# A change to a kernel

A Trainium2 kernel in raw Bass. Each change is traced through the code before it is run; then its result is given, and at the end why.

## The inputs

From the reference program:

~~~python
kernel_name = 'mk_vit_tower_postln_d2_tok_img256_r4_44db8b'
~~~

The reference program's inputs, by name, type and shape:

~~~text
x: float32 [32, 64, 64, 2]
L0_tok_t: float32 [64]
L0_tok_mean_t: float32 [32, 64, 2]
L0_tok_gamma_t: float32 [32, 64, 1]
L0_attn_W_in: float32 [256, 64]
L0_attn_W_xproj: float32 [48, 128]
L0_attn_W_dt: float32 [128, 16]
L0_attn_b_dt: float32 [128]
L0_attn_A_log_f: float32 [128, 16]
L0_attn_A_log_b: float32 [128, 16]
L0_attn_D_f: float32 [128]
L0_attn_D_b: float32 [128]
L0_attn_W_global: float32 [256, 256]
L0_attn_b_global: float32 [256]
L0_attn_W_gate: float32 [256, 256]
L0_attn_b_gate: float32 [256]
L0_attn_W_out: float32 [64, 256]
L0_ffn_route_id: int32 [64]
L0_ffn_Wi: float32 [128, 64]
L0_ffn_bi: float32 [128]
L0_ffn_Wr: float32 [2, 16, 128, 128]
L0_ffn_br: float32 [2, 16, 128]
L0_ffn_Ws: float32 [2, 1, 128, 128]
L0_ffn_bs: float32 [2, 1, 128]
L0_ffn_Wo: float32 [64, 128]
L0_ffn_bo: float32 [64]
L1_attn_Wq: float32 [64, 64]
L1_attn_Wk: float32 [64, 64]
L1_attn_Wv: float32 [64, 64]
L1_ffn_gate_w: float32 [64, 16]
L1_ffn_gate_b: float32 [16]
L1_ffn_w1: float32 [16, 64, 128]
L1_ffn_b1: float32 [16, 128]
L1_ffn_w2: float32 [16, 128, 64]
L1_ffn_b2: float32 [16, 64]
L1_ffn_gamma: float32 [64]
L1_ffn_beta: float32 [64]
~~~

## The kernel

This version passes the check below. Parts that the changes do not touch are left out, as marked.

~~~python
from contextlib import ExitStack
import math
import numpy as np
import concourse.bass as bass
from concourse import mybir
F32 = mybir.dt.float32
F32R = mybir.dt.float32r
BF16 = mybir.dt.bfloat16
I32 = mybir.dt.int32
U32 = mybir.dt.uint32
ALU = mybir.AluOpType
ACT = mybir.ActivationFunctionType
AX_X = mybir.AxisListType.X
P = 128
B, L, D = 32, 64, 64
TOK = B * L
TILES = TOK // P
BANK = 512
CHUNKS = TOK // BANK
C = 32
FEAT = 4
DI, NS, DR = 128, 16, 16
HALF = TOK // 2
HB = B // 2
NL, E, HID = 2, 16, 128
GROUPS = 64
GT = TOK // GROUPS
EPS = 1e-5
LN_ROW = 2.0 ** -10
LN_SCALE = LN_ROW ** 2
LN_CLAMP = 2.0 ** 70
LN_OVERFLOW = 2.0 ** 128 * LN_SCALE
OBS_W, SA, SC = 1500.0, 20.0, 90.0
CENTERS = ((5.0, 6.0), (-5.0, -6.0))
LOG_2PI = float(np.log(2.0 * np.pi))
def bass_vit_tower(nc, t, out):
    ctx = ExitStack()
    with ctx:
        sems = {}
        def sem(name):
            if name not in sems:
                sems[name] = ctx.enter_context(nc.semaphore(name))
            return sems[name]
        def sb(name, shape, dt=F32):
            return ctx.enter_context(nc.sbuf_tensor(name, shape, dt))
        ident = sb("ident", [P, P])
        cvec = sb("cvec", [P, 5])
        tmask = sb("tmask", [P, 16])
        gam = sb("gam", [P, 4, C])
        mx = sb("mx", [P, 4, C])
        my = sb("my", [P, 4, C])
# ... lines 52 to 84 left out
        tiny = sb("tiny", [P, 128 + 8])
        coefs = sb("coefs", [P, 2, 4 * C])
        stats = sb("stats", [P, 4, TILES])
        finite = sb("finite", [P, TILES])
        h = sb("h", [P, TILES, D])
        centered = sb("centered", [P, TILES, D])
        with nc.sbuf_tensor("featT", [P, 2, 4, P], F32R) as featT:
            pass
        squares = sb("squares", [P, TILES, D])
        arena = sb("arena", [P, 21 * 1024 + 256])
        K = 1024
        def view(at, shape, parts=P):
            n = int(np.prod(shape))
            v = arena[0:parts, at:at + n]
            if len(shape) == 2:
                v = v.rearrange("p (a b) -> p a b", a=shape[0])
            if len(shape) == 3:
                v = v.rearrange("p (a b c) -> p a b c", a=shape[0], b=shape[1])
            return v
        xin = view(0, [TILES, L, 2])
        feat = view(2 * K, [2, D, FEAT])
        parts = view(2 * K + 512, [2, 4, 2 * D])
        shifted = view(4 * K, [2, 32, C])
        logmax = view(6 * K, [TILES, D])
        expsum = view(7 * K, [TILES, D])
        obstacle = view(8 * K, [TILES, D])
        dx2 = view(9 * K, [2, 2, 2 * D])
        dy2 = view(9 * K + 512, [2, 2, 2 * D])
        below = view(10 * K, [2, 2, 2 * D])
        soft = view(10 * K + 512, [2, 2, 2 * D])
        V = view(14 * K, [TILES, D])
        xysq = centered[:].rearrange("p t d -> p (t d)")[:, 0:4 * D].rearrange("p (j t k) -> p j t k", j=2, k=2)
        table = view(15 * K, [NL, E, HID])
        VT = view(15 * K, [TOK], D)
# ... lines 119 to 156 left out
        with nc.sbuf_tensor("blockdiag", [P, 2, 4, 16, C], F32R) as blockdiag:
            pass
        with nc.sbuf_tensor("scanbufs", [P, 4, HALF], F32) as scanbufs:
# ... lines 160 to 163 left out
        with nc.sbuf_tensor("wsel", [HID, NL, GROUPS, HID], F32) as wsel:
# ... lines 165 to 168 left out
        ps = ctx.enter_context(nc.psum_tensor("ps", [P, 8, BANK], F32))
        def banks(a, b, parts=P):
            return ps[0:parts, a:b, :].rearrange("p b n -> p (b n)")
        def rows(bank):
            return banks(bank, bank + 2).rearrange("p (t d) -> p t d", d=D)
        block = ctx.enter_context(nc.Block())
        @block.sync
        def _(sp):
            def load(dst, name, group):
                sp.dma_start(dst, t[name]).then_inc(sem(group), 16)
            load(xin, "x", "x_loaded")
            load(gam[:], "gam", "coef_loaded")
            load(mx[:], "mx", "coef_loaded")
            load(my[:], "my", "coef_loaded")
            load(cvec[:], "cvec", "coef_loaded")
            load(tmask[:], "tmask", "coef_loaded")
            load(ident[:], "ident", "ident_loaded")
# ... lines 186 to 217 left out
            load(iota16[:], "iota16", "moe_loaded")
            sp.wait_ge(sem("routes_loaded"), 16)
            sp.wait_ge(sem("table_ready"), NL)
            with sp.register("route") as reg:
                with sp.Fori(0, GROUPS) as g:
# ... lines 223 to 227 left out
            sp.wait_ge(sem("y_done"), 4)
            load(w1[0:D], "w1", "moe_loaded")
            load(w1[D:P], "w1", "moe_loaded")
            sp.wait_ge(sem("final_ready"), 1)
            sp.dma_start(out.rearrange("(t p) d -> p t d", p=P), h[:]).then_inc(sem("stored"), 16)
            sp.wait_ge(sem("stored"), 16)
        @block.gpsimd
        def _(pool):
            step = [0]
            def link(ins):
                step[0] += 1
                ins.then_inc(sem("pool_step"), 1)
                pool.wait_ge(sem("pool_step"), step[0])
            pool.memset(feat[:, :, :, 3:4], 1.0).then_inc(sem("feat_const"), 1)
            pool.wait_ge(sem("x_loaded"), 16)
            pool.wait_ge(sem("feat_const"), 1)
            with pool.Fori(0, TILES // 2) as i:
                def build(j):
                    src = xin[:, bass.ds(i * 2 + j, 1), :, :].rearrange("p a t k -> p (a t) k")
                    pool.tensor_tensor(xysq[:, j], src, src, ALU.mult).then_inc(sem("pool_squared"), 1)
                    pool.wait_ge(sem("pool_squared"), i * 2 + j + 1)
                    pool.tensor_tensor(feat[:, j, :, 0:1], xysq[:, j, :, 0:1], xysq[:, j, :, 1:2],
                                       ALU.add).then_inc(sem("feat_built"), 1)
                    pool.tensor_copy(feat[:, j, :, 1:3], src).then_inc(sem("feat_built"), 1)
                def low(j):
                    pool.wait_ge(sem("high_ready"), i * 2 + j + 1)
                    pool.tensor_tensor(parts[:, j, :, D:2 * D], feat[:, j].rearrange("p t f -> p (t f)")
                                       .rearrange("p (q r) -> p q r", q=4), parts[:, j, :, 0:D],
                                       ALU.subtract).then_inc(sem("low_ready"), 1)
                    pool.wait_ge(sem("low_ready"), i * 2 + j + 1)
                build(0)
                build(1)
                low(0)
                low(1)
                w = dx2[:, 0].rearrange("p k n -> p (k n)")
                dd = dy2[:, 0].rearrange("p k n -> p (k n)")
                bl = below[:, 0].rearrange("p k n -> p (k n)")
                sf = soft[:, 0].rearrange("p k n -> p (k n)")
                pool.wait_ge(sem("obs_squared"), i * 4 + 4)
                pool.nop(nofuse=True)
                pool.tensor_scalar(w, w, SA, None, ALU.mult).then_inc(sem("obs_step"), 1)
                pool.wait_ge(sem("obs_step"), i * 3 + 1)
                pool.tensor_tensor(dd, w, dd, ALU.add).then_inc(sem("obs_d"), 1)
                pool.wait_ge(sem("obs_d"), i + 1)
                pool.nop(nofuse=True)
                pool.tensor_scalar(bl, dd, -SC, 0.0, ALU.add, ALU.min).then_inc(sem("obs_step"), 1)
                pool.wait_ge(sem("obs_step"), i * 3 + 2)
                pool.wait_ge(sem("obs_ln"), i + 1)
                pool.tensor_tensor(sf, sf, bl, ALU.subtract).then_inc(sem("obs_step"), 1)
                pool.wait_ge(sem("obs_step"), i * 3 + 3)
                pool.tensor_tensor(obstacle[:, bass.ds(i * 2, 2), :].rearrange("p a t -> p (a t)"), soft[:, 0, 0, :],
                                   soft[:, 0, 1, :], ALU.add).then_inc(sem("obs_done"), 1)
                pool.wait_ge(sem("obs_done"), i + 1)
            pool.wait_ge(sem("mamba_loaded"), 7 * 16)
            pool.tensor_copy(sel[:], sel32[:].unsqueeze(2).broadcast_to([96, 32, P])).then_inc(sem("sel_ready"), 1)
            for half in range(2):
                with pool.Fori(0, NS // 2) as n2:
                    for j in range(2):
                        pool.wait_ge(sem("B_copied"), n2 * 2 + (half * NS + j + 1))
                        for d in range(2):
                            pool.wait_ge(sem(f"scanned{d}"), n2 * 2 + (half * NS + j + 1))
                        pool.tensor_tensor(dBu[j], Bcopy[j], du[:, half * HALF:(half + 1) * HALF], ALU.mult)\
                            .then_inc(sem("dBu_ready"), 1)
# ... lines 291 to 301 left out
        def _(act):
            def layernorm_part(n):
                act.wait_ge(sem("centered"), n)
                act.activation(squares[:], squares[:] if n == 1 else centered[:], ACT.Square, scale=LN_ROW)\
                   .then_inc(sem("squared"), 1)
                act.wait_ge(sem("varsum"), n)
                act.activation(stats[:, 3, :], stats[:, 2, :], ACT.Sqrt, bias=cvec[:, 4:5],
                               scale=1.0 / D).then_inc(sem("rooted"), 1)
            act.preload_act_table_set("natural_log_exp_and_others")
            act.wait_ge(sem("coef_loaded"), 5 * 16)
            act.activation(tiny[:, 0:4 * C], gam[:].rearrange("p a b -> p (a b)"), ACT.Ln)\
               .then_inc(sem("lng_ready"), 1)
            act.wait_ge(sem("coefs_ready"), 1)
            act.activation(coefs[:, 1, :].bitcast(F32R), coefs[:, 0, :], ACT.Copy).then_inc(sem("coefs_high"), 1)
            act.wait_ge(sem("x_loaded"), 16)
            act.wait_ge(sem("centers_ready"), 1)
            with act.Fori(0, TILES // 2) as i:
                for k in range(2):
                    for a, dst in enumerate((dx2, dy2)):
                        at = 128 + 2 * k + a
                        act.activation(dst[:, 0, k, :].rearrange("p (a t) -> p a t", a=2),
                                       xin[:, bass.ds(i * 2, 2), :, a], ACT.Square,
                                       bias=tiny[:, at:at + 1]).then_inc(sem("obs_squared"), 1)
                for j in range(2):
                    act.wait_ge(sem("feat_built"), (i * 2 + j) * 2 + 2)
                    act.wait_ge(sem("parts_free"), i * 2 + j + 1)
                    act.activation(parts[:, j, :, 0:D].bitcast(F32R), feat[:, j].rearrange("p t f -> p (t f)")
                                   .rearrange("p (q r) -> p q r", q=4), ACT.Copy).then_inc(sem("high_ready"), 1)
                for j in range(2):
                    act.wait_ge(sem("feat_turned"), i * 2 + j + 1)
                    act.wait_ge(sem("featT_free"), i * 2 + j + 1)
                    act.activation(featT[:, j], ps[:, 4 + j, :].rearrange("p (a n) -> p a n", a=4),
                                   ACT.Copy).then_inc(sem("featT_ready"), 1)
                    for g in range(2):
                        act.wait_ge(sem("shifted"), (i * 2 + j) * 2 + (g + 1 + 2))
                        act.activation(shifted[:, g], shifted[:, g], ACT.Exp).then_inc(sem("exp_ready"), 1)
                    if j == 0:
                        sf = soft[:, 0].rearrange("p k n -> p (k n)")
                        act.wait_ge(sem("obs_d"), i + 1)
                        act.activation(sf, dy2[:, 0].rearrange("p k n -> p (k n)"), ACT.Abs, bias=tiny[:, 132:133])\
                           .then_inc(sem("obs_e"), 1)
                        act.wait_ge(sem("obs_e"), i * 2 + 1)
                        act.activation(sf, sf, ACT.Exp, scale=-1.0).then_inc(sem("obs_e"), 1)
                        act.wait_ge(sem("obs_e"), i * 2 + 2)
                        act.activation(sf, sf, ACT.Ln, bias=1.0).then_inc(sem("obs_ln"), 1)
                act.wait_ge(sem("obs_done"), i + 1)
            act.wait_ge(sem("expsum_ready"), 2 * TILES)
            act.activation(expsum, expsum, ACT.Ln).then_inc(sem("lnsum_ready"), 1)
            act.wait_ge(sem("V_turned"), 1)
            act.wait_ge(sem("routed_loaded"), NL * GROUPS * 16)
            act.activation(VT[:, 0:HALF], banks(4, 6, D), ACT.Copy).then_inc(sem("VT_a"), 1)
            act.wait_ge(sem("mamba_loaded"), 7 * 16)
            act.activation(Aneg[:], Aneg[:], ACT.Exp).then_inc(sem("A_exp"), 1)
            for c in range(CHUNKS):
                act.wait_ge(sem("xz_done"), c + 1)
# ... lines 357 to 366 left out
            act.wait_ge(sem("sp_abs"), 1)
            act.activation(spa, spa, ACT.Exp, scale=-1.0).then_inc(sem("sp_e"), 1)
            act.wait_ge(sem("sp_e"), 1)
            act.activation(spa, spa, ACT.Ln, bias=1.0).then_inc(sem("sp_ln"), 1)
            act.wait_ge(sem("A_ready"), 1)
            act.wait_ge(sem("du_ready"), 1)
            act.wait_ge(sem("scanned0"), 2)
            act.wait_ge(sem("scanned1"), 2)
            for half in range(2):
                dl = delta[:, half * HALF:(half + 1) * HALF].rearrange("p (b l) -> p b l", l=L)
                with act.Fori(0, NS // 2) as n2:
                    for j in range(2):
                        k = half * NS + j
                        act.wait_ge(sem("Bn_ready"), n2 * 2 + (k + 1))
                        act.wait_ge(sem("dBu_ready"), n2 * 2 + (k + 1))
                        act.activation(Bcopy[j], banks(0, 2), ACT.Copy).then_inc(sem("B_copied"), 1)
                        for d in range(2):
                            act.wait_ge(sem(f"scanned{d}"), n2 * 2 + (k + 2))
# ... lines 385 to 443 left out
        def _(pe):
            def turn_rows(src, name):
                for i in range(TILES):
                    mm = pe.transpose(ps[0:D, 4 + i // 4, (i % 4) * P:(i % 4) * P + P], src[:, i, :], ident[:])
                mm.then_inc(sem(name), 1)
            pe.wait_ge(sem("ident_loaded"), 16)
            pe.nop().then_inc(sem("parts_free"), 2)
            pe.nop().then_inc(sem("featT_free"), 2)
            pe.nop().then_inc(sem("shifted"), 2)
            pe.wait_ge(sem("blockdiag_ready"), 2)
            with pe.Fori(0, TILES // 2) as i:
                for j in range(2):
                    pe.wait_ge(sem("low_ready"), i * 2 + j + 1)
                    for q in range(4):
                        mm = pe.transpose(ps[:, 4 + j, q * P:(q + 1) * P], parts[:, j, q, :], ident[:])
                    mm.then_inc(sem("feat_turned"), 1)
                    pe.wait_ge(sem("feat_turned"), i * 2 + j + 1)
                    pe.nop().then_inc(sem("parts_free"), 1)
                for j in range(2):
                    pe.wait_ge(sem("featT_ready"), i * 2 + j + 1)
                    for g in range(2):
                        pe.wait_ge(sem("shifted"), (i * 2 + j) * 2 + g + 1)
                        for b in range(2):
                            for part in range(2):
                                mm = pe.matmul(ps[:, 2 * g + b, :], featT[:, j, 2 * g + b, :],
                                               blockdiag[:, part, 2 * g + b].rearrange("p a c -> p (a c)"),
                                               start=(part == 0), stop=(part == 1))
                        mm.then_inc(sem("lp_done"), 1)
                    pe.wait_ge(sem("lp_done"), (i * 2 + j) * 2 + 2)
                    pe.nop().then_inc(sem("featT_free"), 1)
# ... lines 474 to 494 left out
            def spread(row, half, bank, name):
                for q in range(2):
                    mm = pe.matmul(ps[:, bank + q, :], sel[:, row, :],
                                   planes[:, half * HALF + q * BANK:half * HALF + (q + 1) * BANK],
                                   start=True, stop=True)
                mm.then_inc(sem(name), 1)
            def accumulate(d):
                for q in range(2):
                    mm = pe.matmul(ps[:, 4 + 2 * d + q, :], ident[:], hC[d][:, q * BANK:(q + 1) * BANK],
                                   start=False, stop=False, skip_group_check=True)
                mm.then_inc(sem(f"y_added{d}"), 1)
# ... lines 506 to 512 left out
            for half in range(2):
# ... lines 514 to 522 left out
                if half:
                    pe.wait_ge(sem("B_copied"), k)
                spread(0, half, 0, "Bn_ready")
                if half:
                    pe.wait_ge(sem("hC_ready1"), k)
                spread(NS, half, 2, "Cn_ready")
                with pe.Fori(0, NS - 1) as n:
                    pe.wait_ge(sem("B_copied"), n + k + 1)
                    spread(bass.ds(n + 1, 1), half, 0, "Bn_ready")
                    pe.wait_ge(sem("hC_ready0"), n + k + 1)
                    pe.wait_ge(sem("hC_ready1"), n + k + 1)
                    spread(bass.ds(n + NS + 1, 1), half, 2, "Cn_ready")
                    accumulate(0)
                    accumulate(1)
                pe.wait_ge(sem("hC_ready0"), k + NS)
                accumulate(0)
                pe.wait_ge(sem("hC_ready1"), k + NS)
                accumulate(1)
# ... lines 541 to 630 left out
                def first(e):
                    pe.wait_ge(sem("z_free"), c * E + e + 1)
                    for part in range(2):
                        mm = pe.matmul(ps[:, e % 4, :], w1s[:, part, e, :], xs[:, bass.ds(c * BANK, BANK)],
                                       start=(part == 0), stop=(part == 1))
                    mm.then_inc(sem("z_done"), 1)
                def second(e):
                    pe.wait_ge(sem("hr_ready"), c * E + e + 1)
                    pe.nop().then_inc(sem("z_free"), 1)
                    if e % 2 == 0:
                        pe.wait_ge(sem("pair_free"), c * (E // 2) + (e // 2 + 1))
                    for q in range(4):
                        at = (e % 2) * 256 + q * D
                        mm = pe.matmul(ps[:, 4 + (e // 2) % 2, at:at + D], hr[:, e % 4, q * P:(q + 1) * P],
                                       w2[:, e, :], start=True, stop=True)
                    mm.then_inc(sem("eo_done"), 1)
# ... lines 647 to 653 left out
        def _(dve):
            step = [0]
            def link(ins):
                step[0] += 1
                ins.then_inc(sem("dve_step"), 1)
                dve.wait_ge(sem("dve_step"), step[0])
            def event(ins, name, n):
                ins.then_inc(sem(name), 1)
                dve.wait_ge(sem(name), n)
            def over_rows(x):
                return x.unsqueeze(2).broadcast_to([P, TILES, D])
            def over_tiles(x):
                return x.unsqueeze(1).broadcast_to([P, TILES, D])
# ... lines 667 to 690 left out
            for k, cc in enumerate((-CENTERS[0][0], -CENTERS[0][1], -CENTERS[1][0], -CENTERS[1][1], -SC)):
                link(dve.memset(tiny[:, 128 + k:129 + k], cc))
            dve.memset(stats[:, 3, 0:1], 0.0).then_inc(sem("centers_ready"), 1)
            dve.wait_ge(sem("coef_loaded"), 5 * 16)
            fl = lambda x: x.rearrange("p a b -> p (a b)")
            G, MX, MY = fl(gam[:]), fl(mx[:]), fl(my[:])
            W = coefs[:, 0, :]
            T1, T2 = (fl(squares[:])[:, k * 128:(k + 1) * 128] for k in range(2))
            link(dve.tensor_scalar(W, MX, cvec[:, 1:2], cvec[:, 0:1], ALU.mult, ALU.add))
            link(dve.scalar_tensor_tensor(W, MY, cvec[:, 2:3], W, ALU.mult, ALU.add))
            link(dve.tensor_tensor(T1, MX, MX, ALU.mult))
            link(dve.tensor_tensor(T2, MY, MY, ALU.mult))
            link(dve.tensor_tensor(T1, T1, T2, ALU.add))
            link(dve.scalar_tensor_tensor(W, T1, cvec[:, 3:4], W, ALU.mult, ALU.add))
            link(dve.tensor_tensor(T1, G, G, ALU.mult))
            link(dve.reciprocal(T2, T1))
            link(dve.tensor_tensor(W, W, T2, ALU.mult))
            dve.wait_ge(sem("lng_ready"), 1)
            link(dve.tensor_scalar(T1, tiny[:, 0:4 * C], 4.0, 2.0 * LOG_2PI, ALU.mult, ALU.add))
            event(dve.scalar_tensor_tensor(W, T1, cvec[:, 3:4], W, ALU.mult, ALU.add), "coefs_ready", 1)
            dve.wait_ge(sem("coefs_high"), 1)
            link(dve.tensor_tensor(W, W, coefs[:, 1, :], ALU.subtract))
            for part in range(2):
                src = coefs[:, 1 - part, :].rearrange("p (q c) -> p q c", q=4)
                for q in range(4):
# ... lines 716 to 722 left out
            with dve.Fori(0, TILES // 2) as i:
                def shift(j, g):
                    n = j * 2 + g
                    src = banks(2 * g, 2 * g + 2).rearrange("p (t c) -> p t c", c=C)
                    m = logmax[:, bass.ds(i * 2 + j, 1), g * 32:g * 32 + 32].rearrange("p a t -> p (a t)")
                    dve.wait_ge(sem("lp_done"), i * 4 + n + 1)
                    dve.tensor_reduce(m, src, AX_X, ALU.max).then_inc(sem("max_ready"), 1)
                    dve.wait_ge(sem("max_ready"), i * 4 + (n + 1))
                    dve.tensor_tensor(shifted[:, g], src, m.unsqueeze(2).broadcast_to([P, 32, C]),
                                      ALU.subtract).then_inc(sem("shifted"), 1)
                def total(j, g):
                    dve.wait_ge(sem("exp_ready"), i * 4 + j * 2 + g + 1)
                    s = expsum[:, bass.ds(i * 2 + j, 1), g * 32:g * 32 + 32].rearrange("p a t -> p (a t)")
                    dve.tensor_reduce(s, shifted[:, g], AX_X, ALU.add).then_inc(sem("expsum_ready"), 1)
                    dve.wait_ge(sem("expsum_ready"), i * 4 + j * 2 + g + 1)
                shift(0, 0)
                shift(0, 1)
                total(0, 0)
                shift(1, 0)
                total(0, 1)
                shift(1, 1)
                total(1, 0)
                total(1, 1)
            dve.wait_ge(sem("obs_done"), TILES // 2)
            dve.wait_ge(sem("lnsum_ready"), 1)
            link(dve.tensor_tensor(logmax, logmax, expsum, ALU.add))
            link(dve.tensor_scalar(logmax, logmax, -math.log(C), None, ALU.add))
            event(dve.scalar_tensor_tensor(V, obstacle, OBS_W, logmax, ALU.mult, ALU.add), "V_ready", 1)
            dve.wait_ge(sem("V_turned"), 1)
            dve.wait_ge(sem("routed_loaded"), NL * GROUPS * 16)
            dve.tensor_copy(VT[:, HALF:TOK], banks(6, 8, D)).then_inc(sem("VT_b"), 1)
            dve.wait_ge(sem("A_exp"), 1)
# ... lines 755 to 786 left out
                        dve.wait_ge(sem("Cn_ready"), n2 * 2 + (at + 1))
# ... lines 788 to 791 left out
                        dve.wait_ge(sem("hC_ready0"), n2 * 2 + (at + 1))
                        dve.wait_ge(sem("hC_ready1"), n2 * 2 + (at + 1))
# ... lines 794 to 892 left out
def kernel(**inputs):
# ... lines 894 to 898 left out
    def by_feature(x):
        x = np.repeat(x.T.reshape(4, 16, 1, C), FEAT, axis=2).reshape(4, D, C).transpose(1, 0, 2)
        return c(np.concatenate([x, x], 0))
    def everywhere(x, parts=P):
        return c(np.broadcast_to(x, (parts, x.size)))
    f = np.arange(P) % FEAT
    cvec = np.zeros((P, 5), np.float32)
    cvec[f == 0, 0] = -0.5
    cvec[f == 1, 1] = 1.0
    cvec[f == 2, 2] = 1.0
    cvec[f == 3, 3] = -0.5
    cvec[:, 4] = EPS * LN_SCALE
    tmask = ((np.arange(P) // FEAT) % 16)[:, None] == np.arange(16)
    m, n = np.arange(P)[:, None] % L, np.arange(L)[None, :]
    arrays = {
        "x": c(a["x"].reshape(TILES, P, L, 2).transpose(1, 0, 2, 3)),
        "gam": by_feature(a["L0_tok_gamma_t"][:, :, 0]),
        "mx": by_feature(a["L0_tok_mean_t"][:, :, 0]),
        "my": by_feature(a["L0_tok_mean_t"][:, :, 1]),
# ... lines 918 to 927 left out
        "sel32": np.tile(np.eye(32, dtype=np.float32), (3, 1)),
# ... lines 929 to 956 left out
    tensors = {k: nc.dram_tensor(f"in_{k}", x.shape, _mybir.dt.from_np(x.dtype), kind="ExternalInput").ap()
               for k, x in arrays.items()}
    out = nc.dram_tensor("out_h", (TOK, D), _mybir.dt.float32, kind="ExternalOutput").ap()
# ... lines 960 to 963 left out
~~~

## The check

Each version is built for the chip and then run in the instruction-level simulator with its race detector on. The run must end, and the outputs must be finite and agree with the reference within bounds. A version can fail by a data race, a semaphore race, a deadlock, NaN or inf, wrong values, a read of memory that it has not written, or a refusal by the build. The simulator fills memory that was never written with NaN and refuses most reads of bytes that still belong to an earlier tile. The race detector takes semaphore waits and drains, with what follows from them, as order. Queue order serves between TensorE's matmuls and transposes, except in the row-tile case below; on another engine it does not order a compute instruction's write after an earlier compute instruction's read, whatever the distance. It also counts as data races, when nothing orders them, two engines on one PSUM bank and 32-partition quadrant, reads included; two matmuls from different row tiles of one tiling mode into one bank and quadrant; and two Pool instructions in which different Q7 cores both read or both write the same 16 partitions, the cores being counted from each operand's start partition. A wait on an engine's compute instruction covers its earlier compute instructions. Most reads of SBUF or PSUM bytes last written under another tensor's name are refused, padding included.

## Change 1, to the kernel above

~~~diff
--- before.py
+++ after.py
@@ -18,13 +18,18 @@
 BANK = 512
 CHUNKS = TOK // BANK
 C = 32
-FEAT = 4
+GROUP_T = 16
+TG = D // GROUP_T
+ROUND = 2 * P
+ROUNDS = TOK // ROUND
 DI, NS, DR = 128, 16, 16
 HALF = TOK // 2
 HB = B // 2
 NL, E, HID = 2, 16, 128
 GROUPS = 64
 GT = TOK // GROUPS
+COEF_LOADS = 6
+PICKS = GROUPS // (ROUNDS - 2)
 EPS = 1e-5
 LN_ROW = 2.0 ** -10
 LN_SCALE = LN_ROW ** 2
@@ -44,11 +49,13 @@
         def sb(name, shape, dt=F32):
             return ctx.enter_context(nc.sbuf_tensor(name, shape, dt))
         ident = sb("ident", [P, P])
-        cvec = sb("cvec", [P, 5])
+        cvec = sb("cvec", [P, 3])
         tmask = sb("tmask", [P, 16])
-        gam = sb("gam", [P, 4, C])
-        mx = sb("mx", [P, 4, C])
-        my = sb("my", [P, 4, C])
+        gam = sb("gam", [P, TG, C])
+        mean = sb("mean", [P, TG, C])
+        gam_t = sb("gam_t", [D, C])
+        mean_t = sb("mean_t", [D, 2, C])
+        ones3 = sb("ones3", [3, P], BF16)
         WinT = sb("WinT", [D, 2 * DI])
         WxT = sb("WxT", [DI, 48])
         WdtT = sb("WdtT", [DR, DI])
@@ -86,10 +93,10 @@
         coefs = sb("coefs", [P, 2, 4 * C])
         stats = sb("stats", [P, 4, TILES])
         finite = sb("finite", [P, TILES])
+        with nc.sbuf_tensor("features", [P, 2, TG, ROUND], F32R) as features:
+            pass
         h = sb("h", [P, TILES, D])
         centered = sb("centered", [P, TILES, D])
-        with nc.sbuf_tensor("featT", [P, 2, 4, P], F32R) as featT:
-            pass
         squares = sb("squares", [P, TILES, D])
         arena = sb("arena", [P, 21 * 1024 + 256])
         K = 1024
@@ -102,8 +109,7 @@
                 v = v.rearrange("p (a b c) -> p a b c", a=shape[0], b=shape[1])
             return v
         xin = view(0, [TILES, L, 2])
-        feat = view(2 * K, [2, D, FEAT])
-        parts = view(2 * K + 512, [2, 4, 2 * D])
+        points = view(2 * K, [2, TG, ROUND])
         shifted = view(4 * K, [2, 32, C])
         logmax = view(6 * K, [TILES, D])
         expsum = view(7 * K, [TILES, D])
@@ -113,7 +119,9 @@
         below = view(10 * K, [2, 2, 2 * D])
         soft = view(10 * K + 512, [2, 2, 2 * D])
         V = view(14 * K, [TILES, D])
-        xysq = centered[:].rearrange("p t d -> p (t d)")[:, 0:4 * D].rearrange("p (j t k) -> p j t k", j=2, k=2)
+        const_t = view(11 * K, [4, C], D)
+        const_parts = view(11 * K + 128, [3, C // 2], D).bitcast(BF16)
+        const_rows = view(12 * K, [TG, BANK // 2], 3).bitcast(BF16)
         table = view(15 * K, [NL, E, HID])
         VT = view(15 * K, [TOK], D)
         u = view(0, [TOK])
@@ -178,10 +186,13 @@
                 sp.dma_start(dst, t[name]).then_inc(sem(group), 16)
             load(xin, "x", "x_loaded")
             load(gam[:], "gam", "coef_loaded")
-            load(mx[:], "mx", "coef_loaded")
-            load(my[:], "my", "coef_loaded")
+            load(mean[:], "mean", "coef_loaded")
+            load(gam_t[:], "gam_t", "coef_loaded")
+            load(mean_t[:], "mean_t", "coef_loaded")
             load(cvec[:], "cvec", "coef_loaded")
             load(tmask[:], "tmask", "coef_loaded")
+            for j in range(2):
+                sp.dma_start(points[:, j], t["points"][j]).then_inc(sem("points_loaded"), 16)
             load(ident[:], "ident", "ident_loaded")
             load(routes[:], "routes", "routes_loaded")
             load(WinT[:], "WinT", "mamba_loaded")
@@ -219,12 +230,21 @@
             sp.wait_ge(sem("routes_loaded"), 16)
             sp.wait_ge(sem("table_ready"), NL)
             with sp.register("route") as reg:
-                with sp.Fori(0, GROUPS) as g:
+                def pick(g):
                     sp.reg_load(reg, routes[0:1, bass.ds(g, 1)])
                     e = sp.snap(reg, min_val=0, max_val=E - 1)
                     for l in range(NL):
                         sp.dma_start(wsel[:, l, bass.ds(g, 1), :], table[:, l, bass.ds(e, 1), :])\
                           .then_inc(sem("routed_loaded"), 16)
+                with sp.Fori(0, ROUNDS // 2 - 1) as i:
+                    for j in range(2):
+                        sp.wait_ge(sem("low_ready"), (i * 2 + j) * 2 + 2)
+                        sp.dma_start(points[:, j], t["points"][bass.ds(i * 2 + (j + 2), 1)]
+                                     .rearrange("a p q n -> (a p) q n")).then_inc(sem("points_loaded"), 16)
+                        with sp.Fori(0, PICKS) as g:
+                            pick(i * (2 * PICKS) + g + j * PICKS)
+                for g in range((ROUNDS - 2) * PICKS, GROUPS):
+                    pick(g)
             sp.wait_ge(sem("y_done"), 4)
             load(w1[0:D], "w1", "moe_loaded")
             load(w1[D:P], "w1", "moe_loaded")
@@ -238,46 +258,36 @@
                 step[0] += 1
                 ins.then_inc(sem("pool_step"), 1)
                 pool.wait_ge(sem("pool_step"), step[0])
-            pool.memset(feat[:, :, :, 3:4], 1.0).then_inc(sem("feat_const"), 1)
-            pool.wait_ge(sem("x_loaded"), 16)
-            pool.wait_ge(sem("feat_const"), 1)
-            with pool.Fori(0, TILES // 2) as i:
-                def build(j):
-                    src = xin[:, bass.ds(i * 2 + j, 1), :, :].rearrange("p a t k -> p (a t) k")
-                    pool.tensor_tensor(xysq[:, j], src, src, ALU.mult).then_inc(sem("pool_squared"), 1)
-                    pool.wait_ge(sem("pool_squared"), i * 2 + j + 1)
-                    pool.tensor_tensor(feat[:, j, :, 0:1], xysq[:, j, :, 0:1], xysq[:, j, :, 1:2],
-                                       ALU.add).then_inc(sem("feat_built"), 1)
-                    pool.tensor_copy(feat[:, j, :, 1:3], src).then_inc(sem("feat_built"), 1)
-                def low(j):
-                    pool.wait_ge(sem("high_ready"), i * 2 + j + 1)
-                    pool.tensor_tensor(parts[:, j, :, D:2 * D], feat[:, j].rearrange("p t f -> p (t f)")
-                                       .rearrange("p (q r) -> p q r", q=4), parts[:, j, :, 0:D],
-                                       ALU.subtract).then_inc(sem("low_ready"), 1)
-                    pool.wait_ge(sem("low_ready"), i * 2 + j + 1)
-                build(0)
-                build(1)
-                low(0)
-                low(1)
-                w = dx2[:, 0].rearrange("p k n -> p (k n)")
-                dd = dy2[:, 0].rearrange("p k n -> p (k n)")
-                bl = below[:, 0].rearrange("p k n -> p (k n)")
-                sf = soft[:, 0].rearrange("p k n -> p (k n)")
-                pool.wait_ge(sem("obs_squared"), i * 4 + 4)
+            def low(n, j):
+                pool.wait_ge(sem("high_ready"), n + 1)
+                for at in (32, 96):
+                    s = slice(at, at + 32)
+                    pool.tensor_tensor(features[s, j], points[s, j], features[s, j].bitcast(F32), ALU.subtract)\
+                        .then_inc(sem("low_ready"), 1)
+            def obstacle_part(n):
+                w, dd, bl, sf = (x[:, 0].rearrange("p k n -> p (k n)") for x in (dx2, dy2, below, soft))
+                pool.wait_ge(sem("obs_squared"), n * 4 + 4)
                 pool.nop(nofuse=True)
                 pool.tensor_scalar(w, w, SA, None, ALU.mult).then_inc(sem("obs_step"), 1)
-                pool.wait_ge(sem("obs_step"), i * 3 + 1)
+                pool.wait_ge(sem("obs_step"), n * 3 + 1)
                 pool.tensor_tensor(dd, w, dd, ALU.add).then_inc(sem("obs_d"), 1)
-                pool.wait_ge(sem("obs_d"), i + 1)
+                pool.wait_ge(sem("obs_d"), n + 1)
                 pool.nop(nofuse=True)
                 pool.tensor_scalar(bl, dd, -SC, 0.0, ALU.add, ALU.min).then_inc(sem("obs_step"), 1)
-                pool.wait_ge(sem("obs_step"), i * 3 + 2)
-                pool.wait_ge(sem("obs_ln"), i + 1)
+                pool.wait_ge(sem("obs_step"), n * 3 + 2)
+                pool.wait_ge(sem("obs_ln"), n + 1)
                 pool.tensor_tensor(sf, sf, bl, ALU.subtract).then_inc(sem("obs_step"), 1)
-                pool.wait_ge(sem("obs_step"), i * 3 + 3)
-                pool.tensor_tensor(obstacle[:, bass.ds(i * 2, 2), :].rearrange("p a t -> p (a t)"), soft[:, 0, 0, :],
+                pool.wait_ge(sem("obs_step"), n * 3 + 3)
+                pool.tensor_tensor(obstacle[:, bass.ds(n * 2, 2), :].rearrange("p a t -> p (a t)"), soft[:, 0, 0, :],
                                    soft[:, 0, 1, :], ALU.add).then_inc(sem("obs_done"), 1)
-                pool.wait_ge(sem("obs_done"), i + 1)
+            low(0, 0)
+            low(1, 1)
+            with pool.Fori(0, ROUNDS // 2 - 1) as i:
+                for j in range(2):
+                    obstacle_part(i * 2 + j)
+                    low(i * 2 + (j + 2), j)
+            for n in range(ROUNDS - 2, ROUNDS):
+                obstacle_part(n)
             pool.wait_ge(sem("mamba_loaded"), 7 * 16)
             pool.tensor_copy(sel[:], sel32[:].unsqueeze(2).broadcast_to([96, 32, P])).then_inc(sem("sel_ready"), 1)
             for half in range(2):
@@ -305,46 +315,57 @@
                 act.activation(squares[:], squares[:] if n == 1 else centered[:], ACT.Square, scale=LN_ROW)\
                    .then_inc(sem("squared"), 1)
                 act.wait_ge(sem("varsum"), n)
-                act.activation(stats[:, 3, :], stats[:, 2, :], ACT.Sqrt, bias=cvec[:, 4:5],
+                act.activation(stats[:, 3, :], stats[:, 2, :], ACT.Sqrt, bias=cvec[:, 2:3],
                                scale=1.0 / D).then_inc(sem("rooted"), 1)
             act.preload_act_table_set("natural_log_exp_and_others")
-            act.wait_ge(sem("coef_loaded"), 5 * 16)
-            act.activation(tiny[:, 0:4 * C], gam[:].rearrange("p a b -> p (a b)"), ACT.Ln)\
-               .then_inc(sem("lng_ready"), 1)
+            act.wait_ge(sem("coef_loaded"), COEF_LOADS * 16)
+            act.activation(const_t[:, 3, :], gam_t[:], ACT.Ln).then_inc(sem("lng_ready"), 1)
             act.wait_ge(sem("coefs_ready"), 1)
             act.activation(coefs[:, 1, :].bitcast(F32R), coefs[:, 0, :], ACT.Copy).then_inc(sem("coefs_high"), 1)
-            act.wait_ge(sem("x_loaded"), 16)
-            act.wait_ge(sem("centers_ready"), 1)
-            with act.Fori(0, TILES // 2) as i:
+            act.wait_ge(sem("const_ready"), 3)
+            for k in range(3):
+                act.dma_start(const_rows[k:k + 1].rearrange("a q (t c) -> a (q t) c", c=C), const_parts[:, k, :])\
+                   .then_inc(sem("const_moved"), 16)
+            def high(n, j):
+                act.wait_ge(sem("points_loaded"), n * 16 + 16)
+                act.activation(points[D:P, j], points[D:P, j], ACT.Square).then_inc(sem("points_squared"), 1)
+                act.wait_ge(sem("points_squared"), n + 1)
+                act.activation(features[:, j], points[:, j], ACT.Copy).then_inc(sem("high_ready"), 1)
+            def exponentials(n, more):
+                def exp(j, g):
+                    act.wait_ge(sem("shifted"), n * 4 + (2 * j + g + 1 + 2))
+                    act.activation(shifted[:, g], shifted[:, g], ACT.Exp).then_inc(sem("exp_ready"), 1)
+                exp(0, 0)
                 for k in range(2):
                     for a, dst in enumerate((dx2, dy2)):
                         at = 128 + 2 * k + a
                         act.activation(dst[:, 0, k, :].rearrange("p (a t) -> p a t", a=2),
-                                       xin[:, bass.ds(i * 2, 2), :, a], ACT.Square,
+                                       xin[:, bass.ds(n * 2, 2), :, a], ACT.Square,
                                        bias=tiny[:, at:at + 1]).then_inc(sem("obs_squared"), 1)
+                exp(0, 1)
+                exp(1, 0)
+                sf = soft[:, 0].rearrange("p k n -> p (k n)")
+                act.wait_ge(sem("obs_d"), n + 1)
+                act.activation(sf, dy2[:, 0].rearrange("p k n -> p (k n)"), ACT.Abs, bias=tiny[:, 132:133])\
+                   .then_inc(sem("obs_e"), 1)
+                act.wait_ge(sem("obs_e"), n * 2 + 1)
+                act.activation(sf, sf, ACT.Exp, scale=-1.0).then_inc(sem("obs_e"), 1)
+                act.wait_ge(sem("obs_e"), n * 2 + 2)
+                act.activation(sf, sf, ACT.Ln, bias=1.0).then_inc(sem("obs_ln"), 1)
+                exp(1, 1)
+                if more is not None:
+                    act.wait_ge(sem("lp_done"), n * 4 + 4)
+                    high(n + 2, more)
+                act.wait_ge(sem("obs_done"), n + 1)
+            act.wait_ge(sem("x_loaded"), 16)
+            act.wait_ge(sem("centers_ready"), 1)
+            high(0, 0)
+            high(1, 1)
+            with act.Fori(0, ROUNDS // 2 - 1) as i:
                 for j in range(2):
-                    act.wait_ge(sem("feat_built"), (i * 2 + j) * 2 + 2)
-                    act.wait_ge(sem("parts_free"), i * 2 + j + 1)
-                    act.activation(parts[:, j, :, 0:D].bitcast(F32R), feat[:, j].rearrange("p t f -> p (t f)")
-                                   .rearrange("p (q r) -> p q r", q=4), ACT.Copy).then_inc(sem("high_ready"), 1)
-                for j in range(2):
-                    act.wait_ge(sem("feat_turned"), i * 2 + j + 1)
-                    act.wait_ge(sem("featT_free"), i * 2 + j + 1)
-                    act.activation(featT[:, j], ps[:, 4 + j, :].rearrange("p (a n) -> p a n", a=4),
-                                   ACT.Copy).then_inc(sem("featT_ready"), 1)
-                    for g in range(2):
-                        act.wait_ge(sem("shifted"), (i * 2 + j) * 2 + (g + 1 + 2))
-                        act.activation(shifted[:, g], shifted[:, g], ACT.Exp).then_inc(sem("exp_ready"), 1)
-                    if j == 0:
-                        sf = soft[:, 0].rearrange("p k n -> p (k n)")
-                        act.wait_ge(sem("obs_d"), i + 1)
-                        act.activation(sf, dy2[:, 0].rearrange("p k n -> p (k n)"), ACT.Abs, bias=tiny[:, 132:133])\
-                           .then_inc(sem("obs_e"), 1)
-                        act.wait_ge(sem("obs_e"), i * 2 + 1)
-                        act.activation(sf, sf, ACT.Exp, scale=-1.0).then_inc(sem("obs_e"), 1)
-                        act.wait_ge(sem("obs_e"), i * 2 + 2)
-                        act.activation(sf, sf, ACT.Ln, bias=1.0).then_inc(sem("obs_ln"), 1)
-                act.wait_ge(sem("obs_done"), i + 1)
+                    exponentials(i * 2 + j, j)
+            for n in range(ROUNDS - 2, ROUNDS):
+                exponentials(n, None)
             act.wait_ge(sem("expsum_ready"), 2 * TILES)
             act.activation(expsum, expsum, ACT.Ln).then_inc(sem("lnsum_ready"), 1)
             act.wait_ge(sem("V_turned"), 1)
@@ -372,6 +393,7 @@
             act.wait_ge(sem("du_ready"), 1)
             act.wait_ge(sem("scanned0"), 2)
             act.wait_ge(sem("scanned1"), 2)
+            act.preload_act_table_set("exp_and_others")
             for half in range(2):
                 dl = delta[:, half * HALF:(half + 1) * HALF].rearrange("p (b l) -> p b l", l=L)
                 with act.Fori(0, NS // 2) as n2:
@@ -447,30 +469,22 @@
                     mm = pe.transpose(ps[0:D, 4 + i // 4, (i % 4) * P:(i % 4) * P + P], src[:, i, :], ident[:])
                 mm.then_inc(sem(name), 1)
             pe.wait_ge(sem("ident_loaded"), 16)
-            pe.nop().then_inc(sem("parts_free"), 2)
-            pe.nop().then_inc(sem("featT_free"), 2)
             pe.nop().then_inc(sem("shifted"), 2)
             pe.wait_ge(sem("blockdiag_ready"), 2)
-            with pe.Fori(0, TILES // 2) as i:
+            pe.wait_ge(sem("const_moved"), 3 * 16)
+            with pe.Fori(0, ROUNDS // 2) as i:
                 for j in range(2):
-                    pe.wait_ge(sem("low_ready"), i * 2 + j + 1)
-                    for q in range(4):
-                        mm = pe.transpose(ps[:, 4 + j, q * P:(q + 1) * P], parts[:, j, q, :], ident[:])
-                    mm.then_inc(sem("feat_turned"), 1)
-                    pe.wait_ge(sem("feat_turned"), i * 2 + j + 1)
-                    pe.nop().then_inc(sem("parts_free"), 1)
-                for j in range(2):
-                    pe.wait_ge(sem("featT_ready"), i * 2 + j + 1)
-                    for g in range(2):
-                        pe.wait_ge(sem("shifted"), (i * 2 + j) * 2 + g + 1)
-                        for b in range(2):
-                            for part in range(2):
-                                mm = pe.matmul(ps[:, 2 * g + b, :], featT[:, j, 2 * g + b, :],
-                                               blockdiag[:, part, 2 * g + b].rearrange("p a c -> p (a c)"),
-                                               start=(part == 0), stop=(part == 1))
-                        mm.then_inc(sem("lp_done"), 1)
-                    pe.wait_ge(sem("lp_done"), (i * 2 + j) * 2 + 2)
-                    pe.nop().then_inc(sem("featT_free"), 1)
+                    pe.wait_ge(sem("low_ready"), (i * 2 + j) * 2 + 2)
+                    for tile in range(2):
+                        for g in range(2):
+                            pe.wait_ge(sem("shifted"), (i * 2 + j) * 4 + (tile * 2 + g + 1))
+                            for b in range(2 * g, 2 * g + 2):
+                                for part in range(2):
+                                    pe.matmul(ps[:, b, :], features[:, j, b, tile * P:(tile + 1) * P],
+                                              blockdiag[:, part, b].rearrange("p a c -> p (a c)"),
+                                              start=(part == 0), stop=False)
+                                mm = pe.matmul(ps[:, b, :], ones3[:], const_rows[:, b, :], start=False, stop=True)
+                            mm.then_inc(sem("lp_done"), 1)
             pe.wait_ge(sem("V_ready"), 1)
             turn_rows(V, "V_turned")
             pe.wait_ge(sem("mamba_loaded"), 7 * 16)
@@ -526,18 +540,22 @@
                 if half:
                     pe.wait_ge(sem("hC_ready1"), k)
                 spread(NS, half, 2, "Cn_ready")
-                with pe.Fori(0, NS - 1) as n:
-                    pe.wait_ge(sem("B_copied"), n + k + 1)
-                    spread(bass.ds(n + 1, 1), half, 0, "Bn_ready")
-                    pe.wait_ge(sem("hC_ready0"), n + k + 1)
-                    pe.wait_ge(sem("hC_ready1"), n + k + 1)
-                    spread(bass.ds(n + NS + 1, 1), half, 2, "Cn_ready")
+                pe.wait_ge(sem("B_copied"), k + 1)
+                spread(1, half, 0, "Bn_ready")
+                def state(n, more):
+                    pe.wait_ge(sem("hC_ready0"), n + (k + 1))
+                    pe.wait_ge(sem("hC_ready1"), n + (k + 1))
+                    if more > 0:
+                        spread(bass.ds(n + (NS + 1), 1), half, 2, "Cn_ready")
+                    if more > 1:
+                        pe.wait_ge(sem("B_copied"), n + (k + 2))
+                        spread(bass.ds(n + 2, 1), half, 0, "Bn_ready")
                     accumulate(0)
                     accumulate(1)
-                pe.wait_ge(sem("hC_ready0"), k + NS)
-                accumulate(0)
-                pe.wait_ge(sem("hC_ready1"), k + NS)
-                accumulate(1)
+                with pe.Fori(0, NS - 2) as n:
+                    state(n, 2)
+                state(NS - 2, 1)
+                state(NS - 1, 0)
             pe.wait_ge(sem("gate_loaded"), 5 * 16)
             pe.wait_ge(sem("ymean_ready"), 1)
             for a in range(2):
@@ -691,28 +709,35 @@
             for k, cc in enumerate((-CENTERS[0][0], -CENTERS[0][1], -CENTERS[1][0], -CENTERS[1][1], -SC)):
                 link(dve.memset(tiny[:, 128 + k:129 + k], cc))
             dve.memset(stats[:, 3, 0:1], 0.0).then_inc(sem("centers_ready"), 1)
-            dve.wait_ge(sem("coef_loaded"), 5 * 16)
+            dve.wait_ge(sem("coef_loaded"), COEF_LOADS * 16)
             fl = lambda x: x.rearrange("p a b -> p (a b)")
-            G, MX, MY = fl(gam[:]), fl(mx[:]), fl(my[:])
+            G, M = fl(gam[:]), fl(mean[:])
             W = coefs[:, 0, :]
             T1, T2 = (fl(squares[:])[:, k * 128:(k + 1) * 128] for k in range(2))
-            link(dve.tensor_scalar(W, MX, cvec[:, 1:2], cvec[:, 0:1], ALU.mult, ALU.add))
-            link(dve.scalar_tensor_tensor(W, MY, cvec[:, 2:3], W, ALU.mult, ALU.add))
-            link(dve.tensor_tensor(T1, MX, MX, ALU.mult))
-            link(dve.tensor_tensor(T2, MY, MY, ALU.mult))
-            link(dve.tensor_tensor(T1, T1, T2, ALU.add))
-            link(dve.scalar_tensor_tensor(W, T1, cvec[:, 3:4], W, ALU.mult, ALU.add))
             link(dve.tensor_tensor(T1, G, G, ALU.mult))
             link(dve.reciprocal(T2, T1))
-            link(dve.tensor_tensor(W, W, T2, ALU.mult))
+            link(dve.tensor_scalar(W, M, cvec[:, 1:2], cvec[:, 0:1], ALU.mult, ALU.add))
+            event(dve.tensor_tensor(W, W, T2, ALU.mult), "coefs_ready", 1)
+            a, b, c = (const_t[:, k, :] for k in range(3))
+            link(dve.tensor_tensor(a, mean_t[:, 0, :], mean_t[:, 0, :], ALU.mult))
+            link(dve.tensor_tensor(b, mean_t[:, 1, :], mean_t[:, 1, :], ALU.mult))
+            link(dve.tensor_tensor(a, a, b, ALU.add))
+            link(dve.tensor_tensor(b, gam_t[:], gam_t[:], ALU.mult))
+            link(dve.reciprocal(c, b))
+            link(dve.tensor_tensor(a, a, c, ALU.mult))
             dve.wait_ge(sem("lng_ready"), 1)
-            link(dve.tensor_scalar(T1, tiny[:, 0:4 * C], 4.0, 2.0 * LOG_2PI, ALU.mult, ALU.add))
-            event(dve.scalar_tensor_tensor(W, T1, cvec[:, 3:4], W, ALU.mult, ALU.add), "coefs_ready", 1)
+            link(dve.tensor_scalar(b, const_t[:, 3, :], -2.0, -LOG_2PI, ALU.mult, ALU.add))
+            link(dve.scalar_tensor_tensor(a, a, -0.5, b, ALU.mult, ALU.add))
+            for k in range(3):
+                event(dve.tensor_copy(const_parts[:, k, :], a), "const_ready", k + 1)
+                if k < 2:
+                    link(dve.tensor_tensor(a, a, const_parts[:, k, :], ALU.subtract))
+            link(dve.memset(ones3[:], 1.0))
             dve.wait_ge(sem("coefs_high"), 1)
             link(dve.tensor_tensor(W, W, coefs[:, 1, :], ALU.subtract))
             for part in range(2):
-                src = coefs[:, 1 - part, :].rearrange("p (q c) -> p q c", q=4)
-                for q in range(4):
+                src = coefs[:, 1 - part, :].rearrange("p (q c) -> p q c", q=TG)
+                for q in range(TG):
                     ins = dve.tensor_tensor(blockdiag[:, part, q], src[:, q].unsqueeze(1).broadcast_to([P, 16, C]),
                                             tmask[:].unsqueeze(2).broadcast_to([P, 16, C]), ALU.mult)
                 ins.then_inc(sem("blockdiag_ready"), 1)
@@ -720,29 +745,33 @@
             for l in range(NL):
                 dve.tensor_tensor(table[:, l], table[:, l], WsT[:, l, :].unsqueeze(1).broadcast_to([HID, E, HID]),
                                   ALU.add).then_inc(sem("table_ready"), 1)
-            with dve.Fori(0, TILES // 2) as i:
-                def shift(j, g):
-                    n = j * 2 + g
-                    src = banks(2 * g, 2 * g + 2).rearrange("p (t c) -> p t c", c=C)
-                    m = logmax[:, bass.ds(i * 2 + j, 1), g * 32:g * 32 + 32].rearrange("p a t -> p (a t)")
-                    dve.wait_ge(sem("lp_done"), i * 4 + n + 1)
-                    dve.tensor_reduce(m, src, AX_X, ALU.max).then_inc(sem("max_ready"), 1)
-                    dve.wait_ge(sem("max_ready"), i * 4 + (n + 1))
-                    dve.tensor_tensor(shifted[:, g], src, m.unsqueeze(2).broadcast_to([P, 32, C]),
-                                      ALU.subtract).then_inc(sem("shifted"), 1)
-                def total(j, g):
-                    dve.wait_ge(sem("exp_ready"), i * 4 + j * 2 + g + 1)
-                    s = expsum[:, bass.ds(i * 2 + j, 1), g * 32:g * 32 + 32].rearrange("p a t -> p (a t)")
-                    dve.tensor_reduce(s, shifted[:, g], AX_X, ALU.add).then_inc(sem("expsum_ready"), 1)
-                    dve.wait_ge(sem("expsum_ready"), i * 4 + j * 2 + g + 1)
-                shift(0, 0)
-                shift(0, 1)
-                total(0, 0)
-                shift(1, 0)
-                total(0, 1)
-                shift(1, 1)
-                total(1, 0)
-                total(1, 1)
+            def shift(n, j, g):
+                src = banks(2 * g, 2 * g + 2).rearrange("p (t c) -> p t c", c=C)
+                m = logmax[:, bass.ds(n * 2 + j, 1), g * 32:g * 32 + 32].rearrange("p a t -> p (a t)")
+                dve.wait_ge(sem("lp_done"), n * 4 + (j * 2 + g + 1))
+                dve.tensor_reduce(m, src, AX_X, ALU.max).then_inc(sem("max_ready"), 1)
+                dve.wait_ge(sem("max_ready"), n * 4 + (j * 2 + g + 1))
+                dve.tensor_tensor(shifted[:, g], src, m.unsqueeze(2).broadcast_to([P, 32, C]),
+                                  ALU.subtract).then_inc(sem("shifted"), 1)
+            def total(n, j, g):
+                dve.wait_ge(sem("exp_ready"), n * 4 + (j * 2 + g + 1))
+                s = expsum[:, bass.ds(n * 2 + j, 1), g * 32:g * 32 + 32].rearrange("p a t -> p (a t)")
+                dve.tensor_reduce(s, shifted[:, g], AX_X, ALU.add).then_inc(sem("expsum_ready"), 1)
+                dve.wait_ge(sem("expsum_ready"), n * 4 + (j * 2 + g + 1))
+            def costs(n, first):
+                shift(n, 0, 0)
+                if not first:
+                    total(n - 1, 1, 1)
+                shift(n, 0, 1)
+                total(n, 0, 0)
+                shift(n, 1, 0)
+                total(n, 0, 1)
+                shift(n, 1, 1)
+                total(n, 1, 0)
+            costs(0, True)
+            with dve.Fori(1, ROUNDS) as n:
+                costs(n, False)
+            total(ROUNDS - 1, 1, 1)
             dve.wait_ge(sem("obs_done"), TILES // 2)
             dve.wait_ge(sem("lnsum_ready"), 1)
             link(dve.tensor_tensor(logmax, logmax, expsum, ALU.add))
@@ -897,24 +926,25 @@
     a = {k: np.asarray(x) for k, x in inputs.items()}
     c = np.ascontiguousarray
     def by_feature(x):
-        x = np.repeat(x.T.reshape(4, 16, 1, C), FEAT, axis=2).reshape(4, D, C).transpose(1, 0, 2)
-        return c(np.concatenate([x, x], 0))
+        x = x.transpose(1, 2, 0).reshape(TG, 2 * GROUP_T, C).transpose(1, 0, 2)
+        return c(np.tile(x, (4, 1, 1)))
     def everywhere(x, parts=P):
         return c(np.broadcast_to(x, (parts, x.size)))
-    f = np.arange(P) % FEAT
-    cvec = np.zeros((P, 5), np.float32)
-    cvec[f == 0, 0] = -0.5
-    cvec[f == 1, 1] = 1.0
-    cvec[f == 2, 2] = 1.0
-    cvec[f == 3, 3] = -0.5
-    cvec[:, 4] = EPS * LN_SCALE
-    tmask = ((np.arange(P) // FEAT) % 16)[:, None] == np.arange(16)
+    row = np.arange(P)
+    cvec = np.zeros((P, 3), np.float32)
+    cvec[row >= D, 0] = -0.5
+    cvec[row < D, 1] = 1.0
+    cvec[:, 2] = EPS * LN_SCALE
+    tmask = ((row % 32) // 2)[:, None] == np.arange(GROUP_T)
+    points = a["x"].reshape(ROUNDS, ROUND, TG, 2 * GROUP_T).transpose(0, 3, 2, 1)
     m, n = np.arange(P)[:, None] % L, np.arange(L)[None, :]
     arrays = {
         "x": c(a["x"].reshape(TILES, P, L, 2).transpose(1, 0, 2, 3)),
-        "gam": by_feature(a["L0_tok_gamma_t"][:, :, 0]),
-        "mx": by_feature(a["L0_tok_mean_t"][:, :, 0]),
-        "my": by_feature(a["L0_tok_mean_t"][:, :, 1]),
+        "points": c(np.tile(points, (1, 4, 1, 1))),
+        "gam": by_feature(np.broadcast_to(a["L0_tok_gamma_t"], (C, D, 2))),
+        "mean": by_feature(a["L0_tok_mean_t"]),
+        "gam_t": c(a["L0_tok_gamma_t"][:, :, 0].T),
+        "mean_t": c(a["L0_tok_mean_t"].transpose(1, 2, 0)),
         "cvec": cvec,
         "tmask": tmask.astype(np.float32),
         "ident": np.eye(P, dtype=np.float32),
~~~

### Trace

1. The hunks, in the diff's order.
 - Constants: `FEAT` goes; `GROUP_T`=16, `TG`=4, `ROUND`=256, `ROUNDS`=8, `COEF_LOADS`=6, `PICKS`=64//6=10 arrive.
 - Tensors: `cvec` shrinks to 3 columns; `mean`, `gam_t`, `mean_t`, `ones3` are new; `mx`, `my` go.
 - `features` F32R [P,2,4,256] is allocated and released before `h`; `featT` goes.
 - Arena views: `points` at 2K, `const_t` at 11K, `const_parts` at 11K+128, `const_rows` at 12K; `feat`, `parts` go, and so does `xysq`, a view of `centered`.
 - SP: six coefficient loads, two `points` loads, later `points` loads mixed with `pick`.
 - Pool: `low` on partitions 32–63 and 96–127; `obstacle_part`; the trailing `obs_done` wait goes.
 - ACT: constants, three DMAs on `const_moved`, `high`, `exponentials`, one extra table preload.
 - PE: the transposes go; three matmuls per bank into banks 0–3; the state loop is reordered.
 - DVE: the coefficients are split; `costs` is software-pipelined over 8 rounds.
 - Host: `points`, `mean`, masks.

2. Space. `features` is 2·4·256·4 = 8192 bytes. `h` and `centered` are 16·64·4 = 4096 each, so `features` lies under those two. `squares`, used for T1 and T2, lies past it. The old user of `centered`, `xysq`, is gone. The printed part of the cost phase writes neither `h` nor `centered`. In the arena, `points` takes 2·4·256 = 2048 words, 2K to 4K, and ends where `shifted` begins. `const_t` takes 128 words, `const_parts` 48, `const_rows` 1024 (12K to 13K); V starts at 14K. The other views in the left-out lines cannot be checked.

3. Layout of features. Host rows come from `reshape(ROUNDS, ROUND, TG, 2 * GROUP_T)`: row = 2·(t%16)+coordinate, tiled four times. `tmask` uses (row%32)//2, which agrees. Rows 64–127 are squared and carry −0.5; rows 0–63 carry the mean. Rows 32–63 and 96–127 are turned into low parts by Pool, so high plus low is summed. The x² and y² weights are both −0.5/γ², and cross terms carry M/γ². The values are consistent, with γ taken as the same for both coordinates, as the old code did.

4. Constant term. `a` becomes −0.5·|μ|²/γ² − 2·lnγ − LOG_2PI, as before up to grouping. It is split into three bf16 parts. The moves put partition d of `const_parts[:, k, :]` at column d·32 of row k, because "(q t)" counts d. Source and destination each hold 64·32 elements, in the same order. The destination has a leading 1 that the source lacks; the printed code does not show whether the builder minds. `ones3` has K=3, M=128 and bf16 on both sides. `ones3` is set before `blockdiag_ready`, on which PE waits, and `const_moved` is waited for at 48, the total of all three DMAs, so no partial count is used there.

5. First trips of the points stream. SP issues, with no wait between them:
`for j in range(2): sp.dma_start(points[:, j], t["points"][j]).then_inc(sem("points_loaded"), 16)`.
Two DMAs are in flight on one semaphore. ACT then runs `high(0, 0)` with `act.wait_ge(sem("points_loaded"), n * 16 + 16)`, that is, 16 of a possible 32. Does 16 mean that DMA 0 landed? The Trainium skill's page on DMA says that a DMA's increment comes as up to sixteen separate increments from engines that finish independently, and that when two DMAs in flight share a semaphore, early completions of the later one fill the count. Eight increments from each would meet this wait while half of `points[:, 0]` is outstanding.

6. Is there another order for DMA 0 before `high(0, 0)`? ACT's earlier waits are `coef_loaded` at 96, `coefs_ready`, `const_ready`, `x_loaded` and `centers_ready`. The `points` loads are issued on SP after the coefficient loads, and none of those waits concerns them. Issue from the same queue is not completion order; the same page says completion is not FIFO per issuing engine. So the wait for 16 can be met by different increments, and this suspicion stands.

7. A middle trip. For i=0, SP waits `low_ready` ≥ 2 and loads round 2 into j=0, then issues picks, waits `low_ready` ≥ 4 and loads round 3 into j=1. `high(2)` waits for 48. Round 3 needs low(1) only, which does not depend on round 2's load. Both can be in flight again, so the wait for 48 has the same weakness. At the last trip, i=2, rounds 6 and 7 behave alike. Overwriting `points` is safe: `low_ready` 2(n+1) follows both subtractions, and `high_ready` precedes them.

8. Picks. The loop issues 3·2·10 = 60 and the tail range(60,64) issues 4, in all 64 groups. `routed_loaded` still reaches NL·64·16, waited for in full. The register reuse keeps its old form.

9. Pool cores. `low` uses start partitions 32 and 96 with 32 partitions, so cores counted from the operand's start are 0 and 1. `obstacle_part` starts at 0 with 128 partitions, so partitions 32–47 belong to core 2 and 96–111 to core 6. Is `low(1, 1)` ordered before `obstacle_part(0)`? The latter waits `obs_squared` ≥ 4; ACT reaches those after `exp(0, 0)`, thus `shifted` 3, thus `lp_done` 1, thus PE's `low_ready` ≥ 2, which is low(0) alone. `pool.nop(nofuse=True)` is no drain. Nothing waits for `low_ready` 4 on this path. Two Pool instructions with different cores on the same 16 partitions are therefore unordered, which the check counts as a data race. The removed `pool.wait_ge(sem("obs_done"), i + 1)` leaves the same gap between the last add of `obstacle_part(n)` and `low(n + 2)`.

10. Deadlock in the pipeline. DVE `costs(n)`: shift(n,0,0) needs `lp_done` 4n+1, then total(n−1,1,1) needs `exp_ready` 4n. ACT's exp(1,1) of round n−1 comes after `obs_ln`, which needs `obs_d` from Pool, which needs only `obs_squared`. ACT waits `lp_done` 4n+4 after exp(1,1); PE needs `shifted` 4n+4, which counts its two credits, so shift(n,0,1) and shift(n,0,0) suffice beside earlier ones. Overwriting `shifted` g=1 in round n+1 follows total(n,1,1). The cycle does not close on itself.

11. PE state loop. `Bn` for state 1 is issued before the loop; trip n issues row n+2 and `Cn` n+NS+1. With NS=16, n runs 0–13, and trips 14 and 15 finish, so 16 `Bn` and 16 `Cn` per half. B row n+2 waits `B_copied` n+k+2, the copy of row n+1 having left banks 0 and 1. Parts of the consumers are left out.

12. Weighing. Two faults stand: the partial wait on `points_loaded`, met at ACT's first `high(0, 0)`, and the unordered Pool cores, met at `obstacle_part(0)` a whole round of cost work later. The first is the earlier and exists on every schedule, since both loads are issued back to back. The remaining uncertainty is whether the detector reports it as the semaphore race or as the read of `points` it leaves open. The forecast is a semaphore race at `points_loaded`.

Verdict before the run: it fails with a semaphore race (chance of passing: 9 in 100).

### Result

The version failed with a semaphore race.

~~~text
SemaphoreRace: Activation (I-501) waits for semaphore $102 points_loaded >= 16, which can be met by SP (I-59) (incremented it to 16) and also by SP (I-60) (incremented it to 32): on hardware the wait may pass after either.
~~~

## Trying a fix

Steps 5 to 7 found it: I-501 is `high(0, 0)`, I-59 and I-60 are the first `points` loads, sharing `points_loaded`. The patch gives each slot its own semaphore, also in the loop. The patch also closes step 9's Pool gaps with waits on `low_ready` and `obs_done`.

~~~diff
--- before.py
+++ after.py
@@ -193,5 +193,5 @@
             load(tmask[:], "tmask", "coef_loaded")
             for j in range(2):
-                sp.dma_start(points[:, j], t["points"][j]).then_inc(sem("points_loaded"), 16)
+                sp.dma_start(points[:, j], t["points"][j]).then_inc(sem(f"points_loaded{j}"), 16)
             load(ident[:], "ident", "ident_loaded")
             load(routes[:], "routes", "routes_loaded")
@@ -241,5 +241,5 @@
                         sp.wait_ge(sem("low_ready"), (i * 2 + j) * 2 + 2)
                         sp.dma_start(points[:, j], t["points"][bass.ds(i * 2 + (j + 2), 1)]
-                                     .rearrange("a p q n -> (a p) q n")).then_inc(sem("points_loaded"), 16)
+                                     .rearrange("a p q n -> (a p) q n")).then_inc(sem(f"points_loaded{j}"), 16)
                         with sp.Fori(0, PICKS) as g:
                             pick(i * (2 * PICKS) + g + j * PICKS)
@@ -265,4 +265,5 @@
                     pool.tensor_tensor(features[s, j], points[s, j], features[s, j].bitcast(F32), ALU.subtract)\
                         .then_inc(sem("low_ready"), 1)
+                pool.wait_ge(sem("low_ready"), n * 2 + 2)
             def obstacle_part(n):
                 w, dd, bl, sf = (x[:, 0].rearrange("p k n -> p (k n)") for x in (dx2, dy2, below, soft))
@@ -281,4 +282,5 @@
                 pool.tensor_tensor(obstacle[:, bass.ds(n * 2, 2), :].rearrange("p a t -> p (a t)"), soft[:, 0, 0, :],
                                    soft[:, 0, 1, :], ALU.add).then_inc(sem("obs_done"), 1)
+                pool.wait_ge(sem("obs_done"), n + 1)
             low(0, 0)
             low(1, 1)
@@ -328,5 +330,5 @@
                    .then_inc(sem("const_moved"), 16)
             def high(n, j):
-                act.wait_ge(sem("points_loaded"), n * 16 + 16)
+                act.wait_ge(sem(f"points_loaded{j}"), n * 8 + (16 - 8 * j))
                 act.activation(points[D:P, j], points[D:P, j], ACT.Square).then_inc(sem("points_squared"), 1)
                 act.wait_ge(sem("points_squared"), n + 1)
~~~

Round n = 2m + j now waits for 16(m + 1) on its own slot's semaphore, and the next load of that slot follows `low_ready`, hence that wait. The Pool waits count only Pool's own issued instructions, so they close no cycle. One semaphore is added. The remaining risk is a fault the first message hid: a left-out arena view, the K=3 matmul in a shared accumulation, or the reordered state loop. Chance of passing: 77 in 100.

The patched version passed the check.

The pass confirms that the patched version has no reported race; it was not run on a chip. The patch cures the fault and keeps the alternating loads and their overlap. It gives up one thing: Pool no longer starts `obstacle_part` or `low` behind unfinished Pool work, which restores the `obs_done` wait the change had removed. No run tested the Pool waits alone, so that part of the patch is not proven by the message.

## Why change 1 failed

The Trainium skill's page on DMA gives the deciding rule: with two DMAs in flight on one semaphore, a partial count does not name the one that landed. Before the change the tokens came in one load on `x_loaded`, waited for in full. A chip could be harmed: the same page reports stale partitions observed on trn2 in one test program with this pattern.

The trace in hindsight. Steps 5 and 6 decided it, with the right cause and place; step 7 correctly extends it to later pairs.

Step 10 is false in "which needs only `obs_squared`": on Pool's queue `low(n, ·)` precedes `obstacle_part(n-1)` and waits `high_ready` n+1. ACT gives that in an earlier round or the prologue, so no cycle follows.

Step 12 is false in "a whole round of cost work later": four `obs_squared` follow `exp(0, 0)`, which needs `shifted` 3, hence one of round 0's four groups.

The second fault, that of step 9, was not reported in the failing run. The patched version closes its gaps by waits in `low` and `obstacle_part`. The build doubt of step 4 is settled, since the patched version passed. Steps 2 and 11 partly rested on left-out lines.

To carry over. When DMAs share a semaphore and a wait counts only some of them, as with these two alternating slots, check whether the increments of each DMA that the wait does not count are ordered after the wait, or after the increments that it counts. If they are ordered after neither, the threshold does not identify the loads that landed. A semaphore per slot, with reuse ordered after its last wait, is one cure, though not the only one.
